# A change to a kernel

A Trainium2 kernel in raw Bass. Each change is traced through the code before it is run; then its result is given, and at the end why.

## The inputs

From the reference program:

~~~python
kernel_name = 'mk_decoder_postln_d2_seqx_r4_7a6aaf'
~~~

The reference program's inputs, by name, type and shape:

~~~text
x: float32 [8, 256, 256]
ctx_1024: float32 [8, 256, 256]
itok_BxSx64_0_2047: int32 [8, 256, 64]
mask_SxS_bc0: bool [256, 256]
L0_attn_w_qkv: float32 [768, 256]
L0_attn_w_o: float32 [256, 256]
L0_xattn_Wq: float32 [256, 256]
L0_xattn_Wk: float32 [256, 256]
L0_xattn_Wv: float32 [256, 256]
L0_xattn_hist_W: float32 [256, 512]
L0_xattn_hist_b: float32 [512]
L0_xattn_hist_ln_g: float32 [512]
L0_xattn_hist_ln_b: float32 [512]
L0_xattn_ctx_W1: float32 [512, 128]
L0_xattn_ctx_b1: float32 [128]
L0_xattn_ctx_W2: float32 [128, 1]
L0_xattn_ctx_b2: float32 [1]
L0_xattn_kg_W1: float32 [512, 256]
L0_xattn_kg_b1: float32 [256]
L0_xattn_kg_ln_g: float32 [256]
L0_xattn_kg_ln_b: float32 [256]
L0_xattn_kg_W2: float32 [256, 144]
L0_xattn_kg_b2: float32 [144]
L0_xattn_proj_W: float32 [256, 256]
L0_xattn_proj_b: float32 [256]
L0_ffn_norm1_w: float32 [256]
L0_ffn_norm2_w: float32 [256]
L0_ffn_Wq: float32 [256, 256]
L0_ffn_Wdkv: float32 [128, 256]
L0_ffn_Wuk: float32 [256, 128]
L0_ffn_Wuv: float32 [256, 128]
L0_ffn_Wo: float32 [256, 256]
L0_ffn_ln_g: float32 [128]
L0_ffn_ln_b: float32 [128]
L0_ffn_gate_w: float32 [4, 256]
L0_ffn_gate_b: float32 [4]
L0_ffn_W1: float32 [4, 1024, 256]
L0_ffn_b1: float32 [4, 1024]
L0_ffn_W2: float32 [4, 256, 1024]
L0_ffn_b2: float32 [4, 256]
L1_attn_qkv_w: float32 [768, 256]
L1_attn_qkv_b: float32 [768]
L1_attn_w1w: float32 [64, 256]
L1_attn_w2w: float32 [64, 256]
L1_attn_r1w: float32 [64, 256]
L1_attn_r2w: float32 [64, 256]
L1_attn_memv_w: float32 [256, 256]
L1_attn_memv_b: float32 [256]
L1_attn_memg_w: float32 [16, 256]
L1_attn_memg_b: float32 [16]
L1_attn_mem_scale: float32 [16]
L1_attn_iter_mix: float32 []
L1_attn_out_w: float32 [256, 256]
L1_attn_out_b: float32 [256]
L1_attn_decay_logits: float32 [16]
L1_xattn_W_q: float32 [256, 256]
L1_xattn_W_kv_down: float32 [128, 256]
L1_xattn_W_kv_up: float32 [512, 128]
L1_xattn_W_out: float32 [256, 256]
L1_ffn_W_Q: float32 [256, 256]
L1_ffn_W_K: float32 [256, 256]
L1_ffn_W_O: float32 [256, 256]
L1_ffn_W_inv: float32 [256, 256]
L1_ffn_V_fwd: float32 [8, 256, 64]
L1_ffn_W_fwd: float32 [8, 256, 64]
L1_ffn_U_fwd: float32 [8, 256, 64]
L1_ffn_b_fwd: float32 [8, 256]
L1_ffn_V_inv: float32 [8, 256, 64]
L1_ffn_W_inv_exp: float32 [8, 256, 64]
L1_ffn_U_inv: float32 [8, 256, 64]
L1_ffn_b_inv: float32 [8, 256]
L1_ffn_router_w1: float32 [256, 256]
L1_ffn_router_b1: float32 [256]
L1_ffn_router_w2: float32 [8, 256]
L1_ffn_router_b2: float32 [8]
L1_ffn_alpha_bi: float32 []
L1_ffn_expert_bias: float32 [8]
~~~

## The kernel

This version passes the check below. Parts that the changes do not touch are left out, as marked.

~~~python
from contextlib import ExitStack
from dataclasses import dataclass
import numpy as np
import concourse.bass as bass
from concourse import mybir
F32 = mybir.dt.float32
BF16 = mybir.dt.bfloat16
I32 = mybir.dt.int32
ALU = mybir.AluOpType
ACT = mybir.ActivationFunctionType
AX = mybir.AxisListType
P = 128
B, T, D = 8, 256, 256
TT = T // P
KT = D // P
H, HD = 16, 16
# ... lines 17 to 23 left out
NEG = -1.0e30
LN_EPS = 1e-5
# ... lines 26 to 45 left out
HIST_AT, HIST_N = offsets(HIST)
LAY0_AT, LAY0_N = offsets(LAY0)
LAY1_AT, LAY1_N = offsets(LAY1)
CONST_AT, CONST_N = offsets(CONST)
class Steps:
    def __init__(self, eng, own):
        self.eng, self.own, self.count, self.open = eng, own, {}, {}
    def post(self, ins, sem=None):
        sem = self.own if sem is None else sem
        n = self.count.get(sem.name, 0) + 1
        self.count[sem.name] = n
        ins.then_inc(sem, 1)
        self.open[sem.name] = (sem, n)
        return ins
    def settle(self):
        for sem, n in self.open.values():
            self.eng.wait_ge(sem, n)
        self.open = {}
class Ring:
    def __init__(self, banks, full, free):
        self.banks, self.full, self.free, self.filled, self.taken = banks, full, free, 0, 0
    def claim(self, pe):
        i, n = self.filled % len(self.banks), self.filled // len(self.banks)
        if n:
            pe.wait_ge(self.free[i], n)
        return self.banks[i]
    def fill(self, ins):
        ins.then_inc(self.full[self.filled % len(self.banks)], 1)
        self.filled += 1
    def moved(self, pe):
        for i in range(len(self.banks)):
            n = (self.filled - i + len(self.banks) - 1) // len(self.banks)
            if n:
                pe.wait_ge(self.free[i], n)
    def take(self, eng):
        i = self.taken % len(self.banks)
        eng.wait_ge(self.full[i], self.taken // len(self.banks) + 1)
        return self.banks[i]
    def release(self, steps, ins):
        steps.post(ins, self.free[self.taken % len(self.banks)])
        self.taken += 1
# ... lines 87 to 94 left out
def decoder(nc, x, ctxT, itok, hist, lay0, lay1, const, negm, feat, gate_d, kern_d, x4_d, q_d, k_d, out):
    with ExitStack() as ctx:
# ... lines 97 to 99 left out
        def S(name):
            if name not in names:
                names[name] = ctx.enter_context(nc.semaphore(name))
            return names[name]
        SC = ctx.enter_context(nc.psum_tensor("SC", [P, 512], F32))
        SM = [ctx.enter_context(nc.psum_tensor(f"SM{i}", [P, 512], F32)) for i in range(2)]
        PT = [ctx.enter_context(nc.psum_tensor(f"PT{i}", [P, 512], F32)) for i in range(2)]
        OA = ctx.enter_context(nc.psum_tensor("OA", [P, 512], F32))
        PJ = [ctx.enter_context(nc.psum_tensor(f"PJ{i}", [P, 512], F32)) for i in range(2)]
        oa_free = S("oa_free")
        qkv_full, qkv_free = [S(f"qkv_full{i}") for i in range(3)], [S(f"qkv_free{i}") for i in range(3)]
        pj_full, pj_free = [S(f"pj_full{i}") for i in range(3)], [S(f"pj_free{i}") for i in range(3)]
        arena = sb("arena", [P, max(LAY0_N, LAY1_N + 9700, HIST_N)])
        const_sb = sb("const_sb", [P, CONST_N])
        KB = sb("KB", [P, B * 144])
        kcols = sb("kcols", [P, KT, B * 9])
        HIST0 = arena.shape[1] - HIST_N
        def hist_w(name):
            a, n = HIST_AT[name]
            return arena[:, HIST0 + a:HIST0 + a + n]
# ... lines 120 to 125 left out
        def c(name):
            a, n = CONST_AT[name]
            return const_sb[:, a:a + n]
        def k3(ap, k):
            return ap.rearrange("p (k n) -> p k n", k=k)
        ident = c("ident")
        identb = sb("identb", [P, P], BF16)
        notmask = sb("notmask", [P, TT, T])
        masks = sb("masks", [P, 2, TT, T], BF16)
        ones = sb("ones", [P, T])
        OUT = sb("OUT", [P, TT, D])
        Xin = sb("Xin", [P, TT, D])
        X = sb("X", [P, TT, D])
        X2 = sb("X2", [P, TT, D])
        Y = sb("Y", [P, TT, D])
        Z = sb("Z", [P, TT, D])
        XT = sb("XT", [P, KT, T + 1])
        YT = sb("YT", [P, KT, T])
        CT = sb("CT", [P, KT, T])
        VS = sb("VS", [P, TT, H, 32])
        PRS = sb("PRS", [P, 8 * TT * T])
        QF = sb("QF", [P, KT, T + 2])
        KF = sb("KF", [P, KT, T + 2])
        mask_in = OUT[:].bitcast(I32)
        PR = [PRS[:, i * 512:(i + 1) * 512].rearrange("p (t n) -> p t n", t=TT) for i in range(4)]
        PS = [PRS[:, 2048 + i * 512:2560 + i * 512].rearrange("p (k n) -> p k n", k=2) for i in range(4)]
# ... lines 152 to 154 left out
        OT = sb("OT", [P, KT, T + 1])
# ... lines 156 to 158 left out
        AM = [sb(f"AM{i}", [P, TT, T + 2]) for i in range(2)]
# ... lines 160 to 165 left out
        small = sb("small", [P, 128])
        def norm(name):
            return Norm(sb("stats" + name, [P, TT, 6]), sb("mv" + name, [P, TT, 2]), sb("var" + name, [P, TT]),
                        sb("rstd" + name, [P, TT]), S("var_ready" + name), S("rstd_ready" + name))
        norm_a, norm_b = norm("_a"), norm("_b")
        stats, mv, var, rstd = norm_a.stats, norm_a.mv, norm_a.var, norm_a.rstd
        square = sb("square", [P, TT])
        rrms = sb("rrms", [P, TT])
        CC = sb("CC", [P, B, 4])
        big = sb("big", [P, H * (T + 2)])
# ... lines 176 to 179 left out
        QM = sb("QM", [P, 2, KT, T + 2])
        kcol = sb("kcol", [P, KT, 9])
        rT = sb("rT", [H, T])
        flag = sb("flag", [1, 1], I32)
# ... lines 184 to 186 left out
        parq = sb("parq", [P, 2])
        par1 = sb("par1", [P, 2])
# ... lines 189 to 202 left out
        def columns(pe, bank, w, actT, m0=0):
# ... lines 204 to 210 left out
        def two(bank, n=256):
            return bank[:, 0:2 * n].rearrange("p (a b) -> p a b", a=2)
# ... lines 213 to 221 left out
        def move(dve, st, ring, dst):
            bank = ring.take(dve)
            ring.release(st, dve.tensor_copy(dst, two(bank)))
        def tiles(src):
            return [src[:, t * D:(t + 1) * D] for t in range(TT)]
        def token_tiles(src):
            return [src[:, t, :] for t in range(TT)]
        def root_pool(pool, w, n):
            pool.wait_ge(w.var_ready, n)
            pool.tensor_tensor(w.rstd[:], w.var[:], c("half").broadcast_to([P, TT]), ALU.pow).then_inc(w.rstd_ready, 1)
        def moments(dve, st, w, src):
            for t in range(TT):
                st.post(dve.bn_stats(w.stats[:, t, :], src[t]))
            st.settle()
            for t in range(TT):
                st.post(dve.bn_aggr(w.mv[:, t, :], w.stats[:, t, :]))
            st.settle()
        def layernorm(dve, st, w, dst, src, n, flag=None):
            moments(dve, st, w, src)
            st.post(dve.tensor_scalar(w.var[:], w.mv[:, :, 1], 1.0, LN_EPS, ALU.mult, ALU.add), w.var_ready)
            dve.wait_ge(w.rstd_ready, n)
            for t in range(TT):
                st.post(dve.tensor_scalar(dst[t], src[t], w.mv[:, t, 0:1], w.rstd[:, t:t + 1],
                                          ALU.subtract, ALU.mult), flag)
# ... lines 246 to 297 left out
        ORDER = [8 * k + 2 * j + e for k in range(KT) for e in range(2) for j in range(4)]
# ... lines 299 to 310 left out
        def attention_pe(pe, mode, inst, KFd, between=None):
# ... lines 312 to 314 left out
            NB = len(banks)
# ... lines 316 to 334 left out
            def scores(i):
# ... lines 336 to 349 left out
                for s, h in pair:
# ... lines 351 to 357 left out
                    pe.matmul(bank[:, lo:hi], identb[:], flat(mask)[:, lo:hi], start=False, stop=True,
                              skip_group_check=True).then_inc(S("scores_ready"), 1)
# ... lines 360 to 392 left out
            def values(i):
# ... lines 394 to 396 left out
                for k in range(TT):
                    for d in range(2):
# ... lines 399 to 402 left out
                        src = PS[n % 4][:, 1, 0:P] if lo else PS[n % 4][:, k, :]
# ... lines 404 to 436 left out
        def attention_act(act, mode, inst):
            banks = score_banks(mode)
            NB = len(banks)
            base = inst * H
            lag = flip_lag(mode)
            def move_probs(s):
# ... lines 443 to 446 left out
                if causal_like(mode):
                    dst, src = PS[n % 4].rearrange("p k t -> p (k t)")[:, 0:3 * P], PT[n % 2][:, 0:3 * P]
                else:
                    dst, src = PS[n % 4], two(PT[n % 2])
                act.activation(dst, src, ACT.Copy).then_inc(S("probs_moved"), 1)
            def exponentials(s):
# ... lines 453 to 457 left out
                for t in range(TT):
                    r = region(mode, t)
                    cols = P if causal_like(mode) and t == 0 else T
                    dst, src = PR[n % 4][:, t, 0:cols], banks[s % NB][:, r * T:r * T + cols]
# ... lines 462 to 467 left out
            for i in range(attention_slots(mode)):
# ... lines 469 to 474 left out
                if i == attention_slots(mode) - 1:
                    act.wait_ge(S("values_done"), PAIRS * (inst + 1))
                    act.activation(YT[:], two(OA), ACT.Copy).then_inc(oa_free, 1)
# ... lines 478 to 483 left out
        def attention_dve(dve, st, mode, inst, counts=None, between=None):
            base = inst * H
            banks = score_banks(mode)
            NB = len(banks)
# ... lines 488 to 538 left out
        def clear_block():
            sems = list(names.values())
            with nc.Block() as block:
                @block.sync
                def _(sp):
                    for s in sems[0::5]:
                        sp.sem_clear(s)
                @block.scalar
                def _(act):
                    for s in sems[1::5]:
                        act.sem_clear(s)
                @block.vector
                def _(dve):
                    for s in sems[2::5]:
                        dve.sem_clear(s)
                @block.gpsimd
                def _(pool):
                    for s in sems[3::5]:
                        pool.sem_clear(s)
                @block.tensor
# ... lines 559 to 740 stand in the diff
                ring.fill(ins)
                ring.moved(pe)
                bank = ring.claim(pe)
# ... lines 744 to 750 stand in the diff
                                    KH.rearrange("h b n -> h (b n)"), start=True, stop=True)
                ring.fill(ins)
# ... lines 753 to 758 stand in the diff
                st.settle()
                st.post(dve.bn_stats(stats[0:B, 0, :], KP))
                st.settle()
# ... lines 762 to 773 stand in the diff
                ring.release(st, dve.tensor_tensor(K2, bank[0:B, 0:144], hist_w("kg_b2")[0:B, :], ALU.add))
                st.settle()
                st.post(dve.tensor_reduce(small[0:B, 16:32], K2v, AX.X, ALU.max))
# ... lines 777 to 782 stand in the diff
                st.post(dve.reciprocal(small[0:B, 48:64], small[0:B, 32:48]))
                st.settle()
# ... lines 785 to 819 stand in the diff
            return KB[:, 144 * b:144 * (b + 1)].rearrange("p (h a s) -> p h a s", h=H, a=3)
        HTv = [big[:, i * MT * T:(i + 1) * MT * T].rearrange("p (m t) -> p m t", m=MT) for i in range(2)]
# ... lines 822 to 830 left out
        def sequence_pe(pe, mode, i, ring, qkv):
# ... lines 832 to 859 left out
            W = k3(w0("xqkv"), 2)
# ... lines 861 to 886 left out
            add_rows(pe, SUM, YT, k3(w0("xproj"), 2)).then_inc(S("sum_ready"), 1)
# ... lines 888 to 924 left out
            add_rows(pe, SUM, YT, k3(w0("mo"), 2)).then_inc(S("sum_ready"), 1)
            yield
        def sequence_act(act, sa, mode, i, qkv, b):
# ... lines 928 to 953 left out
        def sequence_dve(dve, st, mode, i, ring, b):
# ... lines 955 to 1010 left out
            def prepare(slot):
# ... lines 1012 to 1017 stand in the diff
            yield from scale_dve(dve, st, ring, 2 * i)
# ... lines 1019 to 1061 left out
        def sequence_pool(pool, ps, mode, i, b):
# ... lines 1063 to 1094 left out
            def band_rows(s):
# ... lines 1096 to 1098 left out
                for a in range(3):
                    dst = band[s % 2] if a == 0 else btmp
# ... lines 1101 to 1115 left out
            pool.tensor_tensor(rrms[:], square[:], c("half").broadcast_to([P, TT]), ALU.pow).then_inc(S("rrms_ready"), 1)
            yield
            yield
            root_pool(pool, norm_a, 4 * i + 3)
            yield
# ... lines 1121 to 1129 stand in the diff
            bank = rd.claim(pe)
            for t in range(TT):
# ... lines 1132 to 1136 left out
            W = k3(w0("W1"), 2)
# ... lines 1138 to 1141 left out
            def down(e, j):
                if j == 0:
                    bank = rd.claim(pe)
                    pe.wait_ge(ru.free[0], 19 * i + 1 + 4 * (e + 1))
# ... lines 1146 to 1175 left out
            bank = rd.claim(pe)
            for k in range(KT):
# ... lines 1178 to 1186 stand in the diff
                bank = ru.take(act)
                for m in range(2):
                    col = e * MT + 2 * j + m
                    ins = act.activation(HTv[e % 2][:, 2 * j + m, :], bank[:, m * T:(m + 1) * T], ACT.Relu,
                                         bias=w0("b1")[:, col:col + 1])
# ... lines 1192 to 1264 left out
        def store_block(sp, i, b, ru_free, rd_free):
# ... lines 1266 to 1269 left out
                sp.dma_start(feat[b, m].rearrange("o q t -> (o q) t"),
                             FS[64 * (m % 2):64 * (m % 2) + 64, m // 2, :]).then_inc(S("feat_out"), 16)
# ... lines 1272 to 1277 stand in the diff
            ru = Ring([PJ[0]], [S("u_full")], [u_free])
            rd = Ring([PJ[1]], [S("d_full")], [d_free])
            n_seq = sequence_slots(mode)
            def stagger(sequence, mixture):
                alone(sequence(0), n_seq)
                for i in range(1, batches):
                    weave(sequence(i), n_seq, mixture(i - 1), MIXTURE_SLOTS)
                alone(mixture(batches - 1), MIXTURE_SLOTS)
# ... lines 1286 to 1291 stand in the diff
                        sp.dma_start(Xin[:], x_of(i + 1)).then_inc(S("x_in"), 16)
                    if i:
                        store_block(sp, i - 1, out_of(i - 1), u_free, d_free)
# ... lines 1295 to 1303 stand in the diff
                stagger(lambda i: sequence_dve(dve, sta, mode, i, ring, b_of(i)), lambda i: mixture_dve(dve, stb, i, rd))
            @block.gpsimd
            def _(pool):
                ps = Steps(pool, S("pool"))
                stagger(lambda i: sequence_pool(pool, ps, mode, i, b_of(i)), lambda i: mixture_pool(pool, i))
# ... lines 1309 to 1321 stand in the diff
                                    lambda i: x[bass.ds(b, 1)].rearrange("o p t d -> (o p) t d"),
# ... lines 1323 to 1325 left out
        with nc.Block() as block:
            @block.sync
            def _(sp):
                for i in range(B):
                    sp.dma_start(big[i * H:(i + 1) * H, 0:4096].rearrange("h (m n) -> h m n", m=4),
                                 feat[i + 1].rearrange("m (h c) t -> h m (c t)", h=H)).then_inc(S("feat_in"), 16)
                sp.dma_start(Z[:, 0, :], gate_d[1:B + 1].rearrange("b h t -> (b h) t")).then_inc(S("feat_in"), 16)
                sp.dma_start(arena[:, 0:LAY1_N], lay1).then_inc(S("lay1_in"), 16)
                sp.wait_ge(S("lay1_in"), 16)
            pl = big[:, 0:4096].rearrange("p (m c t) -> p m c t", m=4, c=4)
            free = arena[:, LAY1_N:LAY1_N + 7700]
# ... lines 1337 to 1351 left out
            def _(dve):
# ... lines 1353 to 1436 left out
                dve.wait_ge(pj_full[0], 1)
# ... lines 1438 to 1442 left out
            def _(act):
                act.wait_ge(S("feat_in"), 16 * (B + 1))
                act.activation(small[:, 8:9], c("decay"), ACT.Exp, scale=-1.0).then_inc(S("sig_exp"), 1)
                act.activation(small[:, 9:10], c("mix"), ACT.Exp, scale=-1.0).then_inc(S("sig_exp"), 1)
                act.activation(Z[:, 1, :], Z[:, 0, :], ACT.Identity, bias=c("memg_b")).then_inc(S("gate_biased"), 1)
                act.wait_ge(S("gate_biased"), 1)
                act.activation(Z[:, 0, :], Z[:, 1, :], ACT.Exp, scale=-1.0).then_inc(S("sig_exp"), 1)
# ... lines 1450 to 1452 left out
                act.activation(n2, n2, ACT.Exp, scale=-1.0).then_inc(S("score_exp"), 1)
            @block.tensor
            def _(pe):
# ... lines 1456 to 1487 left out
        def reader_pe(pe, i, ring, qkv):
# ... lines 1489 to 1493 left out
            W = k3(w1("qkv"), 2)
# ... lines 1495 to 1865 left out
            def stagger(reader, feed):
                alone(reader(0), READER_SLOTS)
                for i in range(1, B):
                    weave(reader(i), READER_SLOTS, feed(i - 1), FEED_SLOTS)
                alone(feed(B - 1), FEED_SLOTS)
# ... lines 1871 to 1893 left out
            def _(pe):
                stagger(lambda i: reader_pe(pe, i, ring, qkv), lambda i: feed_pe(pe, i, ru, rd, re))
            @block.vector
            def _(dve):
                sta, stb = Steps(dve, S("dve")), Steps(dve, S("dve_b"))
                sta.post(dve.tensor_copy(iotab, c("iota")))
                sta.settle()
                stagger(lambda i: reader_dve(dve, sta, i, ring), lambda i: feed_dve(dve, stb, i, rd, re, S("u_free")))
            @block.gpsimd
            def _(pool):
                stagger(lambda i: reader_pool(pool, i), lambda i: feed_pool(pool, i))
            @block.scalar
            def _(act):
                sa, sm = Steps(act, S("act")), Steps(act, S("act_b"))
                stagger(lambda i: reader_act(act, sa, i, qkv), lambda i: feed_act(act, sm, i, ru))
# ... lines 1909 to 1931 left out
    W = {"hist_W": chunks(a[p + "hist_W"]), "ctx_W1": chunks(a[p + "ctx_W1"]), "ctx_W2": a[p + "ctx_W2"],
         "ctx_b1": col(a[p + "ctx_b1"]), "kg_W1": chunks(a[p + "kg_W1"]), "kg_W2": chunks(a[p + "kg_W2"]),
         "hist_b": row(a[p + "hist_b"]), "hist_g": row(a[p + "hist_ln_g"]), "hist_lb": row(a[p + "hist_ln_b"]),
         "ctx_b2": row(a[p + "ctx_b2"]), "kg_b1": row(a[p + "kg_b1"]), "kg_g": row(a[p + "kg_ln_g"]),
         "kg_lb": row(a[p + "kg_ln_b"]), "kg_b2": row(a[p + "kg_b2"])}
# ... lines 1937 to 1988 left out
    head1 = np.zeros((128, 8), f32)
# ... lines 1990 to 2016 left out
    kern_d = nc.dram_tensor("kern_d", (B, 144), F32, kind="Internal").ap()
# ... lines 2018 to 2025 left out
~~~

## The check

Each version is built for the chip and then run in the instruction-level simulator with its race detector on. The run must end, and the outputs must be finite and agree with the reference within bounds. A version can fail by a data race, a semaphore race, a deadlock, NaN or inf, wrong values, a read of memory that it has not written, or a refusal by the build. The simulator fills memory that was never written with NaN and refuses most reads of bytes that still belong to an earlier tile.

## Change 1, to the kernel above

~~~diff
--- before.py
+++ after.py
@@ -559,182 +559,126 @@
                 def _(pe):
                     for s in sems[4::5]:
                         pe.sem_clear(s)
+        EARLY, LATE = LAY0_AT["W1"][0], LAY0_AT["w1w"][0]
+        HX = [PRS[:, n * 512:(n + 1) * 512].rearrange("p (k t) -> p k t", k=KT) for n in range(B)]
+        EH = [big[:, i * 512:(i + 1) * 512] for i in range(4)]
+        EHT = [big[:, 2048 + i * 1024:3072 + i * 1024].rearrange("p (k t) -> p k t", k=4) for i in range(2)]
+        EG = [arena[:, EARLY + n * 1024:EARLY + (n + 1) * 1024].rearrange("p (t f) -> p t f", t=TT) for n in range(B)]
+        A1 = [Y[:, i, :] for i in range(2)]
+        GROUPS = ((0, 5), (5, 8))
+        AWR = [Z[0:g1 - g0, i, :] for i, (g0, g1) in enumerate(GROUPS)]
+        AWS = [small[0:g1 - g0, 8 + 4 * i:12 + 4 * i] for i, (g0, g1) in enumerate(GROUPS)]
+        AWC = [small[:, 24 + 16 * i:24 + 16 * i + TT * (g1 - g0)].rearrange("p (t n) -> p t n", t=TT) for i, (g0, g1) in enumerate(GROUPS)]
+        LG = [SC, SM[1]]
+        W2P = small[:, 100:116]
+        KP = X2[0:B, 0, :]
+        KG = X2[0:B, 1, :]
+        KPT = YT[:, 0, 0:2 * B].rearrange("p (k b) -> p k b", k=2)
+        K2 = YT[0:B, 1, 0:144]
+        K2v = K2.rearrange("b (h n) -> b h n", n=9)
+        KH = YT[0:H, 0, 64:64 + 72].rearrange("h (b n) -> h b n", b=B)
+        PICK = Xin[0:B].rearrange("b t d -> b (t d)")
+        PICK2 = CT[0:B].rearrange("b t d -> b (t d)")
+        def pick(b):
+            src = PICK if b < 4 else PICK2
+            return src[:, b % 4 * P:(b % 4 + 1) * P]
         with nc.Block() as block:
+            hx = Ring([PJ[0], PJ[1], SM[0]], [S(f"hx_full{i}") for i in range(3)], [S(f"hx_free{i}") for i in range(3)])
+            ht = Ring(PT, [S(f"ht_full{i}") for i in range(2)], [S(f"ht_free{i}") for i in range(2)])
+            a1 = Ring([OA], [S("a1_full")], [S("a1_free")])
+            ring = Ring(PJ, pj_full, pj_free)
             @block.sync
             def _(sp):
+                w = HIST_AT["ctx_W1"][0]
+                sp.dma_start(arena[:, HIST0:HIST0 + w], hist[:, 0:w]).then_inc(S("hist_w_in"), 16)
+                sp.dma_start(HX[0], ctxT[0]).then_inc(S("ctx_in0"), 16)
+                sp.dma_start(arena[:, HIST0 + w:HIST0 + HIST_N], hist[:, w:HIST_N]).then_inc(S("hist_in"), 16)
+                sp.dma_start(HX[1], ctxT[1]).then_inc(S("ctx_in1"), 16)
                 sp.dma_start(const_sb[:], const).then_inc(S("const_in"), 16)
-                sp.dma_start(mask_in, negm).then_inc(S("const_in"), 16)
-                sp.dma_start(arena[:, HIST0:HIST0 + HIST_N], hist).then_inc(S("hist_in"), 16)
+                for n in range(2, B):
+                    sp.dma_start(HX[n], ctxT[n]).then_inc(S(f"ctx_in{n}"), 16)
+                sp.dma_start(mask_in, negm).then_inc(S("mask_in"), 16)
+                sp.dma_start(arena[:, 0:EARLY], lay0[:, 0:EARLY]).then_inc(S("lay0_in"), 16)
+                sp.wait_ge(S("mask_in"), 16)
+                sp.wait_ge(S("lay0_in"), 16)
                 sp.wait_ge(S("flag_ready"), 1)
-            @block.vector
-            def _(dve):
-                st = Steps(dve, S("dve"))
-                st.post(dve.memset(ones[:], 1.0))
-                st.post(dve.memset(OT[:], 0.0))
-                st.post(dve.memset(QM[:], 0.0))
-                st.post(dve.memset(QF[:], 0.0))
-                st.post(dve.memset(KF[:], 0.0))
-                for i in range(2):
-                    st.post(dve.memset(AM[i][:], 0.0))
-                dve.wait_ge(S("const_in"), 32)
-                st.post(dve.tensor_copy(identb[:], ident))
-                for name, dst in (("headq", parq), ("head1", par1)):
-                    st.post(dve.tensor_reduce(dst[:], c(name).rearrange("p (j e) -> p e j", e=2), AX.X, ALU.add))
-                st.post(dve.tensor_scalar(masks[:, 0], mask_in, NEG, None, ALU.mult))
-                for t in range(TT):
-                    st.post(dve.tensor_scalar(masks[:, 1, TT - 1 - t, :], k3(c("causal"), TT)[:, t, :], NEG, None, ALU.mult))
-                st.post(dve.tensor_scalar(notmask[:], mask_in, -1.0, 1.0, ALU.mult, ALU.add))
-                dve.wait_ge(S("hist_in"), 16)
-                st.settle()
-                st.post(dve.tensor_copy(X[:], mask_in))
-                st.settle()
-                st.post(dve.tensor_tensor(X[:], X[:], k3(c("causal"), TT), ALU.not_equal))
-                st.settle()
-                st.post(dve.tensor_reduce(small[:, 0:1], X[:], AX.XY, ALU.add), S("differ_rows"))
-                dve.wait_ge(pj_full[0], 1)
-                st.post(dve.tensor_copy(flag[:], PJ[0][0:1, 0:1]), S("flag_ready"))
             @block.tensor
             def _(pe):
-                pe.wait_ge(S("differ_rows"), 1)
-                pe.matmul(PJ[0][0:1, 0:1], small[:, 0:1], ones[:, 0:1], start=True, stop=True).then_inc(pj_full[0], 1)
-        clear_block()
-        scratch = (big, PRS)
-        EH = [m[:, 0:1024].rearrange("p (t n) -> p t n", t=TT) for m in scratch]
-        EG = [m[:, 1024:2048].rearrange("p (t n) -> p t n", t=TT) for m in scratch]
-        EHT = [m[:, 2048:3072].rearrange("p (k t) -> p k t", k=4) for m in scratch]
-        A1 = [m[:, 3072:3328] for m in scratch]
-        awr = [m[0:1, 3328:3584] for m in scratch]
-        awc = [small[:, 2 * i:2 * i + 2] for i in range(2)]
-        awsum = [small[0:1, 8 + 4 * i:12 + 4 * i] for i in range(2)]
-        hist_x = [CT[:], Z[:]]
-        two_of = range(2)
-        PARTS = B // 2
-        PART = HIST0 // PARTS
-        with nc.Fori(0, B // 2) as pair:
-            with nc.Block() as block:
-                ring = Ring(PJ, pj_full, pj_free)
-                @block.sync
-                def _(sp):
-                    for i in two_of:
-                        sp.dma_start(hist_x[i], ctxT[0:B].rearrange("(n i) p k t -> n i p k t", i=2)[bass.ds(pair, 1), i].rearrange("o p k t -> (o p) k t")).then_inc(S(f"ctx_in{i}"), 16)
-                    sp.dma_start(arena[:, 0:PARTS * PART].rearrange("p (c n) -> p c n", c=PARTS)[:, bass.ds(pair, 1), :],
-                                 lay0[:, 0:PARTS * PART].rearrange("p (c n) -> p c n", c=PARTS)[:, bass.ds(pair, 1), :]
-                                 ).then_inc(S("lay0_in"), 16)
-                    for i in two_of:
-                        sp.wait_ge(S(f"ctx_in{i}"), 16)
-                    sp.wait_ge(S("lay0_in"), 16)
-                @block.tensor
-                def _(pe):
-                    W = k3(hist_w("hist_W"), KT)
-                    for i in two_of:
-                        pe.wait_ge(S(f"ctx_in{i}"), 16)
-                        for t in range(TT):
-                            bank = ring.claim(pe)
-                            for k in range(KT):
-                                ins = pe.matmul(bank[:], hist_x[i][:, k, t * P:(t + 1) * P], W[:, k, :], start=k == 0, stop=k == 1)
-                            ring.fill(ins)
-                    for i in two_of:
-                        pe.wait_ge(S("gelu_done"), TT * (i + 1))
-                        for c2 in range(2):
-                            bank = ring.claim(pe)
-                            for cc in range(2):
-                                for t in range(TT):
-                                    f = (2 * c2 + cc) * P
-                                    ins = pe.transpose(bank[:, cc * T + t * P:cc * T + (t + 1) * P], EG[i][:, t, f:f + P], ident)
-                            ring.fill(ins)
-                        ring.moved(pe)
-                        for k in range(4):
-                            ins = pe.matmul(SM[i][:, 0:T], k3(hist_w("ctx_W1"), 4)[:, k, :], EHT[i][:, k, :],
-                                            start=k == 0, stop=k == 3)
-                        ins.then_inc(S("a1_full"), 1)
-                    for i in two_of:
-                        pe.wait_ge(S("gelu_done"), 2 * TT + 1 + i)
-                        bank = ring.claim(pe)
-                        ring.fill(pe.matmul(bank[0:1, 0:T], hist_w("ctx_W2"), A1[i], start=True, stop=True))
-                    for i in two_of:
-                        pe.wait_ge(S("aw_ready"), i + 1)
-                        bank = ring.claim(pe)
-                        for t in range(TT):
-                            ins = pe.matmul(bank[:, t:t + 1], awr[i][:, t * P:(t + 1) * P], ones[0:1, 0:1], start=True, stop=True)
-                        ring.fill(ins)
-                    ring.moved(pe)
-                    for i in two_of:
-                        bank = ring.claim(pe)
+                W = k3(hist_w("hist_W"), KT)
+                def project(n, t):
+                    if t == 0:
+                        pe.wait_ge(S(f"ctx_in{n}"), 16)
+                    bank = hx.claim(pe)
+                    for k in range(KT):
+                        ins = pe.matmul(bank[:], HX[n][:, k, t * P:(t + 1) * P], W[:, k, :], start=k == 0, stop=k == 1)
+                    hx.fill(ins)
+                def turn(n):
+                    pe.wait_ge(S("gelu_done"), TT * (n + 1))
+                    for c2 in range(2):
+                        bank = ht.claim(pe)
+                        for cc in range(2):
+                            for t in range(TT):
+                                f = (2 * c2 + cc) * P
+                                ins = pe.transpose(bank[:, cc * T + t * P:cc * T + (t + 1) * P], EG[n][:, t, f:f + P], ident)
+                        ht.fill(ins)
+                def hidden(n):
+                    ht.moved(pe)
+                    bank = a1.claim(pe)
+                    for k in range(4):
+                        ins = pe.matmul(bank[:, 0:T], k3(hist_w("ctx_W1"), 4)[:, k, :], EHT[n % 2][:, k, :],
+                                        start=k == 0, stop=k == 3)
+                    a1.fill(ins)
+                def logit(n):
+                    i = 0 if n < GROUPS[0][1] else 1
+                    g0, g1 = GROUPS[i]
+                    pe.wait_ge(S("a1_free"), n + 1)
+                    if n == 0:
+                        pe.wait_ge(S("w2_ready"), 1)
+                    pe.matmul(LG[i][0:g1 - g0, 0:T], W2P[:, 8 - (n - g0):8 - (n - g0) + g1 - g0], A1[n % 2],
+                              start=n == g0, stop=n == g1 - 1, skip_group_check=True).then_inc(S("logit_done"), 1)
+                pe.wait_ge(S("hist_w_in"), 16)
+                for n in range(B + 3):
+                    if 0 <= n - 2 < B:
+                        if n == 2:
+                            pe.wait_ge(S("const_in"), 16)
+                            pe.wait_ge(S("hist_in"), 16)
+                        turn(n - 2)
+                    if n < B:
+                        project(n, 0)
+                    if 0 <= n - 2 < B:
+                        hidden(n - 2)
+                    if n < B:
+                        project(n, 1)
+                    if 0 <= n - 3 < B:
+                        logit(n - 3)
+                def weights(i):
+                    g0, g1 = GROUPS[i]
+                    pe.wait_ge(S("aw_ready"), i + 1)
+                    for t in range(TT):
+                        ins = pe.transpose(PT[i][:, t * (g1 - g0):(t + 1) * (g1 - g0)], AWR[i][:, t * P:(t + 1) * P],
+                                           ident[0:g1 - g0, 0:g1 - g0])
+                    ins.then_inc(S("aw_turned"), 1)
+                def context(i):
+                    g0, g1 = GROUPS[i]
+                    pe.wait_ge(S("awc_ready"), i + 1)
+                    for n in range(g0, g1):
                         for f in range(4):
                             for t in range(TT):
-                                ins = pe.matmul(bank[:, f:f + 1], EG[i][:, t, f * P:(f + 1) * P], awc[i][:, t:t + 1],
-                                                start=t == 0, stop=t == 1)
-                        ring.fill(ins)
-                @block.vector
-                def _(dve):
-                    st = Steps(dve, S("dve"))
-                    for i in two_of:
-                        for t in range(TT):
-                            bank = ring.take(dve)
-                            ring.release(st, dve.tensor_tensor(EH[i][:, t, :], bank[:], hist_w("hist_b"), ALU.add))
-                    for i in two_of:
-                        st.settle()
-                        layernorm(dve, st, norm_a, token_tiles(EH[i]), token_tiles(EH[i]), i + 1)
-                        st.settle()
-                        for t in range(TT):
-                            st.post(dve.tensor_tensor(EH[i][:, t, :], EH[i][:, t, :], hist_w("hist_g"), ALU.mult))
-                        st.settle()
-                        for t in range(TT):
-                            st.post(dve.tensor_tensor(EH[i][:, t, :], EH[i][:, t, :], hist_w("hist_lb"), ALU.add), S("eh_ready"))
-                    for i in two_of:
-                        for c2 in range(2):
-                            move(dve, st, ring, EHT[i][:, 2 * c2:2 * c2 + 2, :])
-                    for i in two_of:
-                        bank = ring.take(dve)
-                        ring.release(st, dve.tensor_scalar(awr[i], bank[0:1, 0:T], hist_w("ctx_b2")[0:1, :], None, ALU.add))
-                    st.settle()
-                    for i in two_of:
-                        st.post(dve.tensor_reduce(awsum[i][:, 0:1], awr[i], AX.X, ALU.max, negate=True), S("awmax"))
-                    for i in two_of:
-                        dve.wait_ge(S("awexp"), i + 1)
-                        st.post(dve.reciprocal(awsum[i][:, 2:3], awsum[i][:, 1:2]))
-                        st.settle()
-                        st.post(dve.tensor_scalar(awr[i], awr[i], awsum[i][:, 2:3], None, ALU.mult), S("aw_ready"))
-                    for i in two_of:
-                        bank = ring.take(dve)
-                        ring.release(st, dve.tensor_copy(awc[i], bank[:, 0:2]))
-                    for i in two_of:
-                        bank = ring.take(dve)
-                        ring.release(st, dve.tensor_copy(CC[:].rearrange("p (n i) f -> p n i f", i=2)[:, bass.ds(pair, 1), i, :].rearrange("p o f -> p (o f)"), bank[:, 0:4]))
-                    st.settle()
-                @block.gpsimd
-                def _(pool):
-                    for n in range(1, 3):
-                        root_pool(pool, norm_a, n)
-                @block.scalar
-                def _(act):
-                    for i in two_of:
-                        for t in range(TT):
-                            act.wait_ge(S("eh_ready"), TT * i + t + 1)
-                            act.activation(EG[i][:, t, :], EH[i][:, t, :], ACT.Gelu).then_inc(S("gelu_done"), 1)
-                    for i in two_of:
-                        act.wait_ge(S("a1_full"), i + 1)
-                        act.activation(A1[i], SM[i][:, 0:T], ACT.Gelu, bias=hist_w("ctx_b1")).then_inc(S("gelu_done"), 1)
-                    for i in two_of:
-                        act.wait_ge(S("awmax"), i + 1)
-                        act.activation(awr[i], awr[i], ACT.Exp, bias=awsum[i][:, 0:1],
-                                       accum_out=awsum[i][:, 1:2]).then_inc(S("awexp"), 1)
-            clear_block()
-        KP = big[0:B, 0:256]
-        KG = big[0:B, 256:512]
-        KPT = big[:, 512:528].rearrange("p (k b) -> p k b", k=2)
-        K2 = big[0:B, 528:672]
-        K2v = K2.rearrange("b (h n) -> b h n", n=9)
-        KH = big[0:H, 700:772].rearrange("h (b n) -> h b n", b=B)
-        with nc.Block() as block:
-            ring = Ring(PJ, pj_full, pj_free)
-            @block.tensor
-            def _(pe):
+                                ins = pe.matmul(SM[0][:, n * 4 + f:n * 4 + f + 1], EG[n][:, t, f * P:(f + 1) * P],
+                                                AWC[i][:, t, n - g0:n - g0 + 1], start=t == 0, stop=t == 1)
+                    return ins
+                ht.moved(pe)
+                hx.moved(pe)
+                weights(0)
+                context(0)
+                weights(1)
+                context(1).then_inc(S("cc_ready"), 1)
+                pe.wait_ge(S("cc_moved"), 1)
                 bank = ring.claim(pe)
                 for f in range(4):
                     ins = pe.matmul(bank[0:B, 0:256], CC[:, :, f], k3(hist_w("kg_W1"), 4)[:, f, :], start=f == 0, stop=f == 3)
                 ring.fill(ins)
-                pe.wait_ge(S("gelu_done"), 1)
+                pe.wait_ge(S("kg_gelu"), 1)
                 bank = ring.claim(pe)
                 for k in range(2):
                     ins = pe.transpose(bank[:, k * B:(k + 1) * B], KG[:, k * P:(k + 1) * P], ident[0:B, 0:B])
@@ -744,7 +688,18 @@
                 for k in range(2):
                     ins = pe.matmul(bank[0:B, 0:144], KPT[:, k, :], k3(hist_w("kg_W2"), 2)[:, k, :], start=k == 0, stop=k == 1)
                 ring.fill(ins)
-                pe.wait_ge(S("k_in"), 32)
+                pe.wait_ge(S("differ_rows"), 1)
+                pe.matmul(OA[0:1, 0:1], small[:, 0:1], ones[:, 0:1], start=True, stop=True).then_inc(S("differ_sum"), 1)
+                pe.wait_ge(S("k_ready"), 1)
+                bank = ring.claim(pe)
+                for n in range(9):
+                    ins = pe.transpose(bank[0:H, n * B:(n + 1) * B], K2v[:, :, n], ident[0:B, 0:B])
+                ring.fill(ins)
+                pe.wait_ge(S("picked"), 2)
+                for b in range(B):
+                    ins = pe.matmul([SM[0], SM[1], SC][b // 3][:, b % 3 * 144:(b % 3 + 1) * 144], pick(b), K2, start=True, stop=True)
+                ins.then_inc(S("kb_ready"), 1)
+                ring.moved(pe)
                 bank = ring.claim(pe)
                 for k in range(KT):
                     ins = pe.matmul(bank[:, k * 72:(k + 1) * 72], k3(c("heads_on"), KT)[0:H, k, :],
@@ -753,6 +708,71 @@
             @block.vector
             def _(dve):
                 st = Steps(dve, S("dve"))
+                st.post(dve.memset(W2P, 0.0))
+                st.settle()
+                def normalize(n):
+                    tiles_ = [EH[(TT * n + t) % 4] for t in range(TT)]
+                    if n >= 2:
+                        dve.wait_ge(S("gelu_done"), TT * (n - 1))
+                    for t in range(TT):
+                        bank = hx.take(dve)
+                        hx.release(st, dve.tensor_tensor(tiles_[t], bank[:], hist_w("hist_b"), ALU.add))
+                    st.settle()
+                    moments(dve, st, norm_a, tiles_)
+                    st.post(dve.tensor_scalar(var[:], mv[:, :, 1], LN_EPS, None, ALU.add), norm_a.var_ready)
+                    for t in range(TT):
+                        st.post(dve.scalar_tensor_tensor(tiles_[t], tiles_[t], mv[:, t, 0:1], hist_w("hist_g"),
+                                                         ALU.subtract, ALU.mult))
+                    st.settle()
+                    dve.wait_ge(norm_a.rstd_ready, n + 1)
+                    for t in range(TT):
+                        st.post(dve.scalar_tensor_tensor(tiles_[t], tiles_[t], rstd[:, t:t + 1], hist_w("hist_lb"),
+                                                         ALU.mult, ALU.add), S("eh_ready"))
+                dve.wait_ge(S("hist_in"), 16)
+                st.post(dve.tensor_copy(W2P[:, 8:9], hist_w("ctx_W2")), S("w2_ready"))
+                for n in range(B):
+                    normalize(n)
+                    if n == 1:
+                        dve.wait_ge(S("const_in"), 16)
+                        st.post(dve.tensor_copy(identb[:], ident))
+                        for name, dst in (("headq", parq), ("head1", par1)):
+                            st.post(dve.tensor_reduce(dst[:], c(name).rearrange("p (j e) -> p e j", e=2), AX.X, ALU.add))
+                        for t in range(TT):
+                            st.post(dve.tensor_scalar(masks[:, 1, TT - 1 - t, :], k3(c("causal"), TT)[:, t, :], NEG, None, ALU.mult))
+                def shifted(i):
+                    g0, g1 = GROUPS[i]
+                    dve.wait_ge(S("logit_done"), g1)
+                    st.post(dve.tensor_scalar(AWR[i], LG[i][0:g1 - g0, 0:T], hist_w("ctx_b2")[0:g1 - g0, :], None, ALU.add))
+                    st.settle()
+                    st.post(dve.tensor_reduce(AWS[i][:, 0:1], AWR[i], AX.X, ALU.max, negate=True), S("awmax"))
+                def divided(i):
+                    dve.wait_ge(S("awexp"), i + 1)
+                    st.post(dve.reciprocal(AWS[i][:, 2:3], AWS[i][:, 1:2]))
+                    st.settle()
+                    st.post(dve.tensor_scalar(AWR[i], AWR[i], AWS[i][:, 2:3], None, ALU.mult), S("aw_ready"))
+                def turned(i):
+                    g0, g1 = GROUPS[i]
+                    dve.wait_ge(S("aw_turned"), i + 1)
+                    st.post(dve.tensor_copy(AWC[i], PT[i][:, 0:TT * (g1 - g0)].rearrange("p (t n) -> p t n", t=TT)), S("awc_ready"))
+                shifted(0)
+                divided(0)
+                shifted(1)
+                turned(0)
+                divided(1)
+                turned(1)
+                dve.wait_ge(S("mask_in"), 16)
+                st.post(dve.tensor_scalar(masks[:, 0], mask_in, NEG, None, ALU.mult))
+                st.post(dve.tensor_scalar(notmask[:], mask_in, -1.0, 1.0, ALU.mult, ALU.add))
+                st.post(dve.tensor_copy(X[:], mask_in))
+                st.settle()
+                st.post(dve.tensor_tensor(X[:], X[:], k3(c("causal"), TT), ALU.not_equal))
+                st.settle()
+                st.post(dve.tensor_reduce(small[:, 0:1], X[:], AX.XY, ALU.add), S("differ_rows"))
+                for dst, b0 in ((PICK, 0), (PICK2, 4)):
+                    st.post(dve.tensor_copy(dst.rearrange("b (n p) -> b n p", n=4),
+                                            ident[0:B, b0:b0 + 4].unsqueeze(2).broadcast_to([B, 4, P])), S("picked"))
+                dve.wait_ge(S("cc_ready"), 1)
+                st.post(dve.tensor_copy(CC[:].rearrange("p b f -> p (b f)"), SM[0][:, 0:4 * B]), S("cc_moved"))
                 bank = ring.take(dve)
                 ring.release(st, dve.tensor_tensor(KP, bank[0:B, 0:256], hist_w("kg_b1")[0:B, :], ALU.add))
                 st.post(dve.memset(var[:], 1.0))
@@ -762,12 +782,10 @@
                 st.post(dve.bn_aggr(mv[0:B, 0, :], stats[0:B, 0, :]))
                 st.settle()
                 st.post(dve.tensor_scalar(var[0:B, 0:1], mv[0:B, 0, 1:2], LN_EPS, None, ALU.add), norm_a.var_ready)
-                dve.wait_ge(norm_a.rstd_ready, 1)
-                st.post(dve.tensor_scalar(KP, KP, mv[0:B, 0, 0:1], rstd[0:B, 0:1], ALU.subtract, ALU.mult))
-                st.settle()
-                st.post(dve.tensor_tensor(KP, KP, hist_w("kg_g")[0:B, :], ALU.mult))
-                st.settle()
-                st.post(dve.tensor_tensor(KP, KP, hist_w("kg_lb")[0:B, :], ALU.add), S("kp_ready"))
+                st.post(dve.scalar_tensor_tensor(KP, KP, mv[0:B, 0, 0:1], hist_w("kg_g")[0:B, :], ALU.subtract, ALU.mult))
+                st.settle()
+                dve.wait_ge(norm_a.rstd_ready, B + 1)
+                st.post(dve.scalar_tensor_tensor(KP, KP, rstd[0:B, 0:1], hist_w("kg_lb")[0:B, :], ALU.mult, ALU.add), S("kp_ready"))
                 bank = ring.take(dve)
                 ring.release(st, dve.tensor_copy(KPT, bank[:, 0:2 * B].rearrange("p (k b) -> p k b", k=2)))
                 bank = ring.take(dve)
@@ -777,6 +795,8 @@
                 st.settle()
                 st.post(dve.tensor_tensor(K2v, K2v, small[0:B, 16:32].unsqueeze(2).broadcast_to([B, H, 9]), ALU.subtract),
                         S("k_shift"))
+                dve.wait_ge(S("differ_sum"), 1)
+                st.post(dve.tensor_copy(flag[:], OA[0:1, 0:1]), S("flag_ready"))
                 dve.wait_ge(S("k_exp"), 1)
                 st.post(dve.tensor_reduce(small[0:B, 32:48], K2v, AX.X, ALU.add))
                 st.settle()
@@ -785,35 +805,59 @@
                 st.post(dve.tensor_tensor(K2v, K2v, small[0:B, 48:64].unsqueeze(2).broadcast_to([B, H, 9]), ALU.mult),
                         S("k_ready"))
                 bank = ring.take(dve)
+                ring.release(st, dve.tensor_copy(KH, bank[0:H, 0:72].rearrange("h (n b) -> h b n", b=B)))
+                bank = ring.take(dve)
                 ring.release(st, dve.tensor_copy(kcols[:], bank[:, 0:144].rearrange("p (k n) -> p k n", k=KT)))
                 st.settle()
             @block.gpsimd
             def _(pool):
-                root_pool(pool, norm_a, 1)
+                ps = Steps(pool, S("pool"))
+                ps.post(pool.memset(ones[:], 1.0))
+                for dst in (OT, QF, KF, AM[0], AM[1], QM, VS):
+                    ps.post(pool.memset(dst[:], 0.0))
+                pool.wait_ge(S("const_in"), 16)
+                for n in range(1, B + 2):
+                    root_pool(pool, norm_a, n)
+                ps.settle()
             @block.scalar
             def _(act):
+                def evict(n):
+                    if n >= 2:
+                        act.wait_ge(S("a1_full"), n - 1)
+                    for c2 in range(2):
+                        bank = ht.take(act)
+                        act.activation(EHT[n % 2][:, 2 * c2:2 * c2 + 2, :], two(bank), ACT.Copy).then_inc(ht.free[c2], 1)
+                        ht.taken += 1
+                def gelu_hidden(n):
+                    if n >= 2:
+                        act.wait_ge(S("logit_done"), n - 1)
+                    bank = a1.take(act)
+                    act.activation(A1[n % 2], bank[:, 0:T], ACT.Gelu, bias=hist_w("ctx_b1")).then_inc(S("a1_free"), 1)
+                    a1.taken += 1
+                for n in range(B + 2):
+                    if 0 <= n - 2 < B:
+                        evict(n - 2)
+                        gelu_hidden(n - 2)
+                    if n < B:
+                        for t in range(TT):
+                            act.wait_ge(S("eh_ready"), TT * n + t + 1)
+                            act.activation(EG[n][:, t, :], EH[(TT * n + t) % 4], ACT.Gelu).then_inc(S("gelu_done"), 1)
+                for i in range(2):
+                    act.wait_ge(S("awmax"), i + 1)
+                    act.activation(AWR[i], AWR[i], ACT.Exp, bias=AWS[i][:, 0:1], accum_out=AWS[i][:, 1:2]).then_inc(S("awexp"), 1)
                 act.wait_ge(S("kp_ready"), 1)
-                act.activation(KG, KP, ACT.Gelu).then_inc(S("gelu_done"), 1)
+                act.activation(KG, KP, ACT.Gelu).then_inc(S("kg_gelu"), 1)
                 act.wait_ge(S("k_shift"), 1)
                 act.activation(K2, K2, ACT.Exp).then_inc(S("k_exp"), 1)
-            @block.sync
-            def _(sp):
-                sp.wait_ge(S("k_ready"), 1)
-                sp.dma_start(kern_d, K2).then_inc(S("k_out"), 16)
-                sp.wait_ge(S("k_out"), 16)
-                sp.dma_start(KB[:], kern_d.rearrange("b n -> (b n)").unsqueeze(0).broadcast_to([P, B * 144])).then_inc(S("k_in"), 16)
-                sp.dma_start(KH, kern_d.rearrange("b (h n) -> h b n", n=9)).then_inc(S("k_in"), 16)
-                sp.wait_ge(S("k_in"), 32)
+                act.wait_ge(S("kb_ready"), 1)
+                for j, bank in enumerate((SM[0], SM[1], SC)):
+                    n = min(3, B - 3 * j) * 144
+                    act.activation(KB[:, j * 432:j * 432 + n], bank[:, 0:n], ACT.Copy).then_inc(S("kb_moved"), 1)
+                act.wait_ge(S("kb_moved"), 3)
         clear_block()
-        with nc.Block() as block:
-            @block.sync
-            def _(sp):
-                sp.dma_start(arena[:, PARTS * PART:LAY0_N], lay0[:, PARTS * PART:LAY0_N]).then_inc(S("lay0_in"), 16)
-                sp.wait_ge(S("lay0_in"), 16)
-            @block.vector
-            def _(dve):
-                dve.memset(VS[:], 0.0)
-        clear_block()
+        def load_rest(sp):
+            sp.dma_start(arena[:, LATE:LAY0_N], lay0[:, LATE:LAY0_N]).then_inc(S("tail_in"), 16)
+            sp.dma_start(arena[:, EARLY:LATE], lay0[:, EARLY:LATE]).then_inc(S("experts_in"), 16)
         def head_taps(b):
             return kcols[:, :, 9 * b:9 * b + 9]
         def token_taps(b):
@@ -1012,6 +1056,8 @@
                 if mode == "near" and slot < 3:
                     combine_high(slot)
                 if slot == 4:
+                    if mode == "near" and i == 0:
+                        dve.wait_ge(S("tail_in"), 16)
                     st.post(dve.tensor_tensor(Y[:], X[:], w0("proj_b").unsqueeze(1).broadcast_to([P, TT, D]), ALU.add),
                             S("biased"))
             yield from attention_dve(dve, st, mode, 2 * i, between=prepare)
@@ -1121,9 +1167,12 @@
             yield from idle(4 + attention_slots("causal") + 2)
             root_pool(pool, norm_a, 4 * (i + 1))
             yield
-        def mixture_pe(pe, i, ru, rd):
+        def mixture_pe(pe, i, ru, rd, loads):
             ZTc = ZT[:]
             pe.wait_ge(S("zn_ready"), 2 * (i + 1))
+            if loads and i == 0:
+                pe.wait_ge(S("tail_in"), 16)
+                pe.wait_ge(S("experts_in"), 16)
             flip(pe, ru, Zb[i % 2])
             yield
             ru.moved(pe)
@@ -1178,9 +1227,11 @@
                 ins = pe.matmul(bank[0:H, 0:T], k3(w0("memg"), 2)[:, k, :], OT[:, k, 1:T + 1], start=k == 0, stop=k == 1)
             rd.fill(ins)
             yield
-        def mixture_act(act, sb_, i, ru):
+        def mixture_act(act, sb_, i, ru, loads):
             bank = ru.take(act)
             ru.release(sb_, act.activation(ZT[:], two(bank), ACT.Copy))
+            if loads and i == 0:
+                act.wait_ge(S("tail_in"), 16)
             yield
             yield
             def relu(e, j):
@@ -1272,6 +1323,7 @@
             sp.wait_ge(rd_free, 6 * (i + 1))
             sp.dma_start(gate_d[b].rearrange("o h t -> (o h) t"), GS[:]).then_inc(S("feat_out"), 16)
         def layer0_programs(block, mode, batches, x_of, out_of, b_of):
+            loads = mode == "near"
             ring = Ring(score_banks("near"), pj_full, pj_free)
             qkv = Ring(score_banks("near"), qkv_full, qkv_free)
             u_free, d_free = S("u_free"), S("d_free")
@@ -1286,6 +1338,8 @@
             @block.sync
             def _(sp):
                 sp.dma_start(Xin[:], x_of(0)).then_inc(S("x_in"), 16)
+                if loads:
+                    load_rest(sp)
                 for i in range(batches):
                     if i + 1 < batches:
                         sp.wait_ge(S("x_used"), i + 1)
@@ -1295,9 +1349,12 @@
                 store_block(sp, batches - 1, out_of(batches - 1), u_free, d_free)
                 sp.wait_ge(S("x_in"), 16 * batches)
                 sp.wait_ge(S("feat_out"), 96 * batches)
+                if loads:
+                    sp.wait_ge(S("tail_in"), 16)
+                    sp.wait_ge(S("experts_in"), 16)
             @block.tensor
             def _(pe):
-                stagger(lambda i: sequence_pe(pe, mode, i, ring, qkv), lambda i: mixture_pe(pe, i, ru, rd))
+                stagger(lambda i: sequence_pe(pe, mode, i, ring, qkv), lambda i: mixture_pe(pe, i, ru, rd, loads))
             @block.vector
             def _(dve):
                 sta, stb = Steps(dve, S("dve")), Steps(dve, S("dve_b"))
@@ -1309,13 +1366,20 @@
             @block.scalar
             def _(act):
                 sa, sm = Steps(act, S("act")), Steps(act, S("act_b"))
-                stagger(lambda i: sequence_act(act, sa, mode, i, qkv, b_of(i)), lambda i: mixture_act(act, sm, i, ru))
+                stagger(lambda i: sequence_act(act, sa, mode, i, qkv, b_of(i)), lambda i: mixture_act(act, sm, i, ru, loads))
         differs = nc.values_load(flag[:])
         with nc.If(differs == 0):
             with nc.Block() as block:
                 layer0_programs(block, "near", B, lambda i: x[i], lambda i: slice(i + 1, i + 2), lambda i: i)
             clear_block()
         with nc.Else():
+            with nc.Block() as block:
+                @block.sync
+                def _(sp):
+                    load_rest(sp)
+                    sp.wait_ge(S("tail_in"), 16)
+                    sp.wait_ge(S("experts_in"), 16)
+            clear_block()
             with nc.Fori(0, B) as b:
                 with nc.Block() as block:
                     layer0_programs(block, "conv", 1,
~~~

### Trace

Step 1. Hunks in order.
- Setup is rewritten. Aliases: HX over PRS; EH and EHT over `big`; EG in `arena` from EARLY; A1 in Y; AWR in Z; AWS, AWC and W2P in `small`; KP/KG in X2; KPT/K2/KH in YT; PICK in Xin and CT. Rings: hx (PJ0, PJ1, SM0), ht (PT), a1 (OA), ring (PJ). The loop over pairs becomes one block for n = 0..7.
- The PE tail gains the differ matmul into OA, K2 transposes and pick matmuls. The DVE gains `normalize`, softmax pieces, masks and CC. The norm of KP is fused, and `flag` is copied from OA.
- Pool takes the memsets and roots 1..9. ACT does evictions, gelus and KB. The trip through kern_d goes.
- `load_rest` loads the tail and experts in the next block, with waits in `prepare`, `mixture_pe`, `mixture_act` and sync; the Else branch loads first.

Step 2. Do the scratch areas fit? PRS is 8*2*256 = 4096 columns, and HX needs 8*512 = 4096. `big` is 16*258 = 4128; EH takes 0..2048 and EHT 2048..4096. EG occupies EARLY to EARLY+8192. The layout lists are left out. Each `HTv` half has MT*T columns and the counts `4 * (e + 1)` with `2 * j + m` suggest MT = 8 and four experts, so W1 and W2 would span about 16384 columns past EARLY. The history weights total roughly 5300 columns, ending at the arena's end, so EG would stay below HIST0. This is an estimate, since the lines are left out.

Step 3. Does the pipeline deadlock? PE n=0,1: projects fill hx 0..3; the claim of the fourth waits `hx_free[0] >= 1`, which DVE gives in normalize(0). PE n=2: turn(0) waits gelu_done 2, which ACT gives at its trip 0. project(2,0) has filled=4, bank 1, waits free[1] >= 1. hidden(0) waits both ht frees through `ht.moved(pe)`; ACT trip 2 evicts first, then waits a1_full. DVE normalize(2) waits `gelu_done >= 2`, already due. PE n=3: turn(1) needs gelu_done 4, hidden(1) needs a1_free 1, logit(0) needs a1_free 1. ACT trip 4: evict(2) waits a1_full 1, gelu_hidden(2) waits logit_done 1, given by PE at n=3. Last trips: ACT trip 9 waits logit_done 6, which is logit(5) at PE n=8; PE n=10 runs logit(7). Nothing waits in a circle.

Step 4. Are reused buffers guarded? EH index (2n+t)%4 repeats after two trips, and the wait TT*(n-1) covers gelus of n-2. EHT[n%2] waits `a1_full >= n-1`, exactly hidden(n-2). A1[n%2] waits logit_done n-1, exactly logit(n-2). For rstd, the pool's next write needs var_ready, posted after an `st.settle()` that drains the eh_ready posts too. For var, DVE rewrites it only after rstd_ready n+1. All match.

Step 5. Do the logits land in the right rows? For n-g0 = j, the window starts at 8-j, so column 8 sits at index j; other columns are zero from `dve.memset(W2P, 0.0)`. For j=4, the window is 4..9; for group 1, j=2 gives 6..9. `start` is only on n == g0, in SC or SM[1], which no other group uses meanwhile. The Trainium skill's PSUM page says a first matmul clears bits for the bank and written quadrants, and later ones add where bits are set. The window form writes the same rows every time, so the sums accumulate correctly. PE waits w2_ready, posted by the copy after the settled memset.

Step 6. Softmax and context. DVE runs shifted(0), divided(0), shifted(1), turned(0), divided(1), turned(1); PE runs weights(0), context(0), weights(1), context(1). awmax, awexp, aw_ready, aw_turned and awc_ready reach 2 in matching order. AWS is 8..16, AWC 24..34 and 40..46. Later `small[0:B, 16:32]` overlaps AWC[0], but that write follows `cc_ready`, hence follows context. SM[0] is both an hx bank and the context target: `hx.moved(pe)` waits 6, 5, 5, which sums to 16 releases. PT is guarded by `ht.moved(pe)`. CC columns n*4+f match `p b f`.

Step 7. Key generator. Ring fills are PJ0, PJ1, PJ0, PJ1, PJ0; DVE takes are KP, KPT, K2, KH, kcols: five and five. KPT is YT row 0 columns 0..16, KH 64..136, K2 is row 1. KH gets `(n b) -> b n` from transposes placed at n*B, so it is right. `ring.moved(pe)` waits 2 and 2 before KH is read. For rstd, DVE waits B+1 = 9 and the pool's `range(1, B + 2)` gives nine roots. The fused form (x - mean)*g then *rstd + b equals the old one. Both tensor inputs start at partition 0.

Step 8. KB. pick(b)[j,p] is ident[j,b], so the product is K2[b] in every partition. Banks: b 0..2 SM0, 3..5 SM1, 6..7 SC, and 432 columns fit 512. SM0 was read before `cc_moved`, which PE waited on; SM1 was read before aw_ready 2; SC before aw_ready 1. ACT waits kb_ready, and copies 432, 432 and 288 columns. PE then writes only PJ0. No bank is shared by two engines.

Step 9. The differ count. `ones` is now written by Pool without its own wait at PE. PE waits differ_rows; DVE had waited rstd_ready, posted by a Pool instruction queued after the memset. Is the memset finished by then? The GPSIMD page says an instruction completes when all eight cores are done, and each core starts the next only after its share, so a later root's completion covers the memset. OA was last read by ACT, and PE waited a1_free 8 in logit(7). `flag` is copied after differ_sum, and sync waits flag_ready.

Step 10. Data arrival. hist_W is behind hist_w_in; ctx_W1 and ident are behind waits at n == 2; hist_b is behind hist_in on DVE; c("half") is behind const_in on Pool; the mask is behind mask_in. ACT's ctx_b1 follows a1_full, itself after hist_in on PE.

Step 11. Late weights. The near branch issues `load_rest` while sequence(0) runs. proj_b is preceded by tail_in on DVE at slot 4, expert weights by both waits on PE, and b1 by tail_in on ACT, with a ring fill from PE after experts_in as well. Is a tail constant read by sequence_act, sequence_pool or sequence_pe before those waits? The visible xqkv, xproj and mo have no new wait and must lie below EARLY; the layout and those bodies are left out, so this stays unproved. The Else branch waits for both loads before its loop, and clear_block follows both branches' loads.

Step 12. Weighing. No printed line gives a failure. The riskiest new access is the deferred tail read in the near branch, closed for the visible reader by `dve.wait_ge(S("tail_in"), 16)`; the next is the Pool-written `ones`, ordered through rstd_ready. If there is a fault, it would likely be a race on an unseen tail constant. The forecast is a pass.

Verdict before the run: it passes the check (chance of passing: 82 in 100).

### Result

The version passed the check. It also gave the right result on a Trainium2 chip.

## Why change 1 passed

A near version failed with a data race:

~~~text
PsumBankConflict: PSUM bank conflict (core 0): PE WRITE(SC) and the earlier DVE READ(SC) both use PSUM bank 0, partitions 0-31, and nothing orders them: the earlier instruction is DVE instruction #96 and engine PE is only synchronized with DVE instructions through #95.
Prior Instruction I-589 : DVE TensorScalarPtr wait:S[logit_done]>=5 out=[dt.float32@Z_set:[[512, 5], [1, 256]]] in=[dt.float32@SC_set:[[512, 5], [1, 256]], dt.float32@arena_set+24251:[[25164, 5], [1, 1]]] op0=AluOpType.add reverse0=False op1=AluOpType.bypass reverse1=False apply_transpose=False is_tensor_scalar_addr=False is_scalar_tensor_tensor=False is_tensor_tensor_scan=False negate_second_output=False  update:S[dve]++1
[cut]
~~~

From that version to this one:

~~~diff
--- before.py
+++ after.py
@@ -570,4 +570,5 @@
         AWS = [small[0:g1 - g0, 8 + 4 * i:12 + 4 * i] for i, (g0, g1) in enumerate(GROUPS)]
         AWC = [small[:, 24 + 16 * i:24 + 16 * i + TT * (g1 - g0)].rearrange("p (t n) -> p t n", t=TT) for i, (g0, g1) in enumerate(GROUPS)]
+        LG = [SC, SM[1]]
         W2P = small[:, 100:116]
         KP = X2[0:B, 0, :]
@@ -583,5 +584,5 @@
             return src[:, b % 4 * P:(b % 4 + 1) * P]
         with nc.Block() as block:
-            hx = Ring([PJ[0], PJ[1], SM[0], SM[1]], [S(f"hx_full{i}") for i in range(4)], [S(f"hx_free{i}") for i in range(4)])
+            hx = Ring([PJ[0], PJ[1], SM[0]], [S(f"hx_full{i}") for i in range(3)], [S(f"hx_free{i}") for i in range(3)])
             ht = Ring(PT, [S(f"ht_full{i}") for i in range(2)], [S(f"ht_free{i}") for i in range(2)])
             a1 = Ring([OA], [S("a1_full")], [S("a1_free")])
@@ -634,5 +635,5 @@
                     if n == 0:
                         pe.wait_ge(S("w2_ready"), 1)
-                    pe.matmul(SC[0:g1 - g0, i * T:(i + 1) * T], W2P[:, 8 - (n - g0):8 - (n - g0) + g1 - g0], A1[n % 2],
+                    pe.matmul(LG[i][0:g1 - g0, 0:T], W2P[:, 8 - (n - g0):8 - (n - g0) + g1 - g0], A1[n % 2],
                               start=n == g0, stop=n == g1 - 1, skip_group_check=True).then_inc(S("logit_done"), 1)
                 pe.wait_ge(S("hist_w_in"), 16)
@@ -742,5 +743,5 @@
                     g0, g1 = GROUPS[i]
                     dve.wait_ge(S("logit_done"), g1)
-                    st.post(dve.tensor_scalar(AWR[i], SC[0:g1 - g0, i * T:(i + 1) * T], hist_w("ctx_b2")[0:g1 - g0, :], None, ALU.add))
+                    st.post(dve.tensor_scalar(AWR[i], LG[i][0:g1 - g0, 0:T], hist_w("ctx_b2")[0:g1 - g0, :], None, ALU.add))
                     st.settle()
                     st.post(dve.tensor_reduce(AWS[i][:, 0:1], AWR[i], AX.X, ALU.max, negate=True), S("awmax"))
~~~

The tightest place is the hand-over of group 0's logits. DVE `shifted(0)` waits only `dve.wait_ge(S("logit_done"), g1)`, which is 5, and reads while PE may already be in `logit(5)`, `logit(6)` or `logit(7)`. Before its `aw_ready` wait, nothing makes PE wait for that read.

`LG = [SC, SM[1]]` keeps it right. Groups 0 and 1 accumulate in different banks, and `hx` was cut to `[PJ[0], PJ[1], SM[0]]` so that SM[1] is free.

The near version put both groups in SC, at `SC[0:g1 - g0, i * T:(i + 1) * T]`. The columns were disjoint, but it was one bank and the same quadrant. The message names that pair: DVE #96 waits logit_done>=5 and reads SC, while a PE write to SC has nothing ordering it. The write is likely the group 1 logit matmul.

The rule is in the message and in the Trainium skill's PSUM page: two engines in the same bank and quadrant must be ordered, whatever the columns. In this block, SC and SM[1] are written again only for KB, after PE has waited `aw_ready` 1 and 2.

The trace in hindsight. The forecast was right. Step 5 touched the deciding fact, "in SC or SM[1], which no other group uses meanwhile", but never set `shifted(0)` beside `logit(5)` to `logit(7)`; step 12 ranked other accesses as riskiest. Recounted: the hx waits 6, 5 and 5 sum to 16, `logit_done` 6 is `logit(5)` at PE n=8, the roots number nine, and KB copies are 432, 432 and 288. 

Step 2 (sizes and layout) and step 11 (tail constants) rested on left-out lines. The pass settles both doubts for the simulator run, and the chip's right result agrees.

To carry over. When a change lets one engine read a finished PSUM accumulation group while PE goes on with the next, check that the two groups lie in different banks; disjoint columns of one bank in the same quadrant still conflict.
